# A change to a kernel

A Trainium2 kernel in Tile for eight cores. Each change is traced through the code before it is run; then its result is given, and at the end why.

## The inputs

From the reference program:

~~~python
kernel_name = 'mk_seq_postln_d1_jaxref_r4_309a5f'
~~~

The reference program's inputs, by name, type and shape, before any split over the cores:

~~~text
L0_attn_x: bfloat16 [8, 512, 256]
L0_attn_in_proj_w: bfloat16 [512, 256]
L0_attn_in_proj_b: bfloat16 [512]
L0_attn_conv_w: bfloat16 [256, 1, 4]
L0_attn_conv_b: bfloat16 [256]
L0_attn_bc_w: bfloat16 [32, 256]
L0_attn_bc_b: bfloat16 [32]
L0_attn_dt_w: bfloat16 [256, 256]
L0_attn_dt_b: bfloat16 [256]
L0_attn_A_log: bfloat16 [256, 16]
L0_attn_D: bfloat16 [256]
L0_attn_out_w: bfloat16 [256, 256]
L0_attn_out_b: bfloat16 [256]
L0_attn_ln_g: bfloat16 [256]
L0_attn_ln_b: bfloat16 [256]
L0_ffn_router_weight: bfloat16 [8, 256]
L0_ffn_router_bias: bfloat16 [8]
L0_ffn_gate_up_proj: bfloat16 [8, 1024, 256]
L0_ffn_gate_up_proj_bias: bfloat16 [8, 1024]
L0_ffn_down_proj: bfloat16 [8, 256, 512]
L0_ffn_down_proj_bias: bfloat16 [8, 256]
~~~

## The kernel

This version passes the check below.

~~~python
import math
from contextlib import ExitStack
import concourse.bass as bass
from concourse import mybir
from concourse.masks import make_identity
F = mybir.dt.float32
B = mybir.dt.bfloat16
AF = mybir.ActivationFunctionType
ALU = mybir.AluOpType
ET = mybir.EngineType
T = 512
D = 256
N = 16
E = 8
LIM = 7.0
ALPHA = 1.702
C7 = ALPHA * LIM / (1.0 + math.exp(-ALPHA * LIM))
EPS = 1e-5
G = 4
NG = N // G
CH = 256
CS = (0, 256, 384)
CL = (256, 128, 128)
NC = len(CS)
NU = 16
class Plan:
    SAME = {"D": 0.13, "A": 0.15, "G": 0.1, "P": 0.0, "S": 0.0}
    def __init__(self, free):
        self.free = dict(free)
        self.ops = []
    def op(self, eng, dur, deps, fn, pr, extra=0.0):
        self.ops.append([eng, dur, [d for d in deps if d is not None], fn, pr, extra])
        return len(self.ops) - 1
    def emit(self):
        n = len(self.ops)
        end, ready = [None] * n, [0.0] * n
        left = [len(o[2]) for o in self.ops]
        users = [[] for _ in range(n)]
        for i, o in enumerate(self.ops):
            for d in o[2]:
                users[d].append(i)
        avail = {e: [] for e in self.free}
        for i, o in enumerate(self.ops):
            if left[i] == 0:
                avail[o[0]].append(i)
        order = []
        while len(order) < n:
            best = None
            for e, q in avail.items():
                if q:
                    t = max(self.free[e], min(ready[i] for i in q))
                    if best is None or t < best[0]:
                        best = (t, e)
            t, e = best
            q = avail[e]
            cand = [i for i in q if ready[i] <= t + 1e-9]
            cand.sort(key=lambda i: (self.ops[i][4], i))
            pick = None
            for i in cand:
                o = self.ops[i]
                ok = True
                for h in q:
                    if ready[h] > t and self.ops[h][4] <= 2 and o[4] > 2 and t + o[1] > ready[h] + 0.35 and ready[h] - t < 0.9:
                        ok = False
                        break
                if ok:
                    pick = i
                    break
            if pick is None:
                self.free[e] = min(ready[h] for h in q if ready[h] > t)
                continue
            i = pick
            o = self.ops[i]
            q.remove(i)
            end[i] = t + o[1]
            self.free[e] = end[i]
            order.append((t, len(order), i))
            for u in users[i]:
                lat = (self.SAME[e] if self.ops[u][0] == e else 0.2) + o[5]
                ready[u] = max(ready[u], end[i] + lat)
                left[u] -= 1
                if left[u] == 0:
                    avail[self.ops[u][0]].append(u)
        for t, _, i in sorted(order):
            self.ops[i][3]()
def unit_of(j):
    if j < 8:
        return 0, j % 2, (j // 2) * 4, 4, j == 7
    c, q = 1 + (j - 8) // 4, (j - 8) % 4
    return c, q % 2, (q // 2) * 8, 8, q == 3
def input_shard_spec():
    return {"L0_attn_x": (("core_a", "core_b", "hbm"), None, None)}
def kernel(tc, ins, outs):
    nc = tc.nc
    out = outs[0]
    x = ins["L0_attn_x"][0]
    bc_dram = nc.dram_tensor("bc_scratch", [2 * N, T], B)
    w_dram = nc.dram_tensor("w_scratch", [E, T], B)
    with ExitStack() as st:
        st.enter_context(tc.manual_schedule(engines={ET.SP, ET.PE, ET.Activation, ET.DVE, ET.Pool}))
        cp = st.enter_context(tc.sbuf_pool(name="const", bufs=1))
        wk = st.enter_context(tc.sbuf_pool(name="work", bufs=2))
        pp = st.enter_context(tc.tile_pool(name="ps", bufs=1, space=bass.MemoryType.PSUM))
        def bank(tag, shape, dtype=F, bufs=1):
            return pp.tile(shape, dtype, name=f"b_{tag}", tag=tag, bufs=bufs)
        c0, c1 = slice(0, CH), slice(CH, T)
        nc.scalar.preload_act_table_set("silu_and_others")
        ident = cp.tile([128, 128], B, name="ident")
        make_identity(nc, ident[:])
        xT = cp.tile([128, 2, T], B, name="xT")
        nc.sync.dma_start_transpose(out=xT[:, :, c0], in_=x[c0, :])
        winT = cp.tile([128, 2, D], B, name="winT")
        nc.sync.dma_start_transpose(out=winT[:], in_=ins["L0_attn_in_proj_w"][0:D, :])
        pbh = cp.tile([128, 10], B, name="pbh")
        cw = cp.tile([128, 2, 4], B, name="cw")
        nc.gpsimd.dma_start(out=cw[:], in_=ins["L0_attn_conv_w"][:, 0, :].rearrange("(c p) k -> p c k", p=128))
        nc.gpsimd.dma_start(out=pbh[:, 0:4], in_=ins["L0_attn_in_proj_b"][:].rearrange("(c p) -> p c", p=128))
        nc.gpsimd.dma_start(out=pbh[:, 4:6], in_=ins["L0_attn_conv_b"][:].rearrange("(c p) -> p c", p=128))
        nc.gpsimd.dma_start(out=pbh[:, 6:8], in_=ins["L0_attn_dt_b"][:].rearrange("(c p) -> p c", p=128))
        wdtT = cp.tile([128, 2, D], B, name="wdtT")
        wbcT = cp.tile([128, 2, 2 * N], B, name="wbcT")
        nc.sync.dma_start_transpose(out=wbcT[:], in_=ins["L0_attn_bc_w"][:, :])
        nc.sync.dma_start_transpose(out=wdtT[:], in_=ins["L0_attn_dt_w"][:, :])
        nc.sync.dma_start_transpose(out=xT[:, :, c1], in_=x[c1, :])
        bcb = cp.tile([32, 1], B, name="bcb")
        nc.gpsimd.dma_start(out=bcb[:], in_=ins["L0_attn_bc_b"][:].unsqueeze(1))
        alog = cp.tile([128, 2, N], B, name="alog")
        nc.gpsimd.dma_start(out=alog[:], in_=ins["L0_attn_A_log"][:, :].rearrange("(c p) n -> p c n", p=128))
        nc.gpsimd.dma_start(out=pbh[:, 8:10], in_=ins["L0_attn_D"][:].rearrange("(c p) -> p c", p=128))
        ones = cp.tile([1, 128], B, name="ones")
        nc.vector.memset(ones[:], 1.0)
        mhalf = cp.tile([128, 2], F, name="mhalf")
        nc.vector.memset(mhalf[:], -0.5)
        xs = cp.tile([128, 2, T + 4], B, name="xs", tag="xs")
        nc.vector.memset(xs[:, :, 0:4], 0.0)
        dA0 = cp.tile([128, 2, N, CH], F, name="dA0", tag="dA0")
        dA1 = cp.tile([128, 2, 2, N, 128], F, name="dA1", tag="dA1")
        nc.vector.memset(dA0[:, :, :, 0], 0.0)
        nc.vector.memset(dA1[:, :, :, :, 0], 0.0)
        cwf = cp.tile([128, 2, 4], F, name="cwf")
        nc.vector.tensor_copy(out=cwf[:], in_=cw[:])
        cdiag = cp.tile([128, 2, 4, 128], B, name="cdiag")
        ddiag = cp.tile([128, 2, 128], B, name="ddiag")
        pb = cp.tile([128, 10], F, name="pb")
        def mk_cdiag(m):
            for k in range(4):
                nc.vector.tensor_scalar(out=cdiag[:, m, k, :], in0=ident[:], scalar1=cwf[:, m, k:k + 1], scalar2=None, op0=ALU.mult)
        sg = cp.tile([128, 2, T], B, name="sg")
        xc = cp.tile([128, 2, T], B, name="xc")
        dt = cp.tile([128, 2, T], F, name="dt", tag="dt")
        dtx = cp.tile([128, 2, T], B, name="dtx")
        bcs = cp.tile([32, T], B, name="bcs")
        A = cp.tile([128, 2, N], F, name="A")
        def inp(c, m):
            sl = slice(c * CH, (c + 1) * CH)
            ps = bank("g", [128, CH], bufs=2)
            for k in range(2):
                nc.tensor.matmul(ps[:], lhsT=winT[:, k, m * 128:(m + 1) * 128], rhs=xT[:, k, sl], start=k == 0, stop=k == 1)
            return ps
        def conv(c, m):
            ps = bank("u", [128, CH], bufs=2)
            for k in range(4):
                nc.tensor.matmul(ps[:], lhsT=cdiag[:, m, k, :], rhs=xs[:, m, 1 + k + c * CH:1 + k + (c + 1) * CH], start=k == 0, stop=k == 3)
            return ps
        def xc_evac(c, m, ps):
            nc.scalar.activation(out=xc[:, m, c * CH:(c + 1) * CH], in_=ps[:], func=AF.Silu, bias=pb[:, 4 + m:5 + m])
        def bc_mm(c):
            sl = slice(c * CH, (c + 1) * CH)
            ps = bank("dn", [32, CH])
            for k in range(2):
                nc.tensor.matmul(ps[:], lhsT=wbcT[:, k, :], rhs=xc[:, k, sl], start=k == 0, stop=k == 1)
            return ps
        def bc_evac(c, ps):
            sl = slice(c * CH, (c + 1) * CH)
            nc.vector.tensor_scalar(out=bcs[:, sl], in0=ps[:], scalar1=bcb[:], scalar2=None, op0=ALU.add)
        def dt_mm(c, m, tag):
            sl = slice(c * CH, (c + 1) * CH)
            ps = bank(tag, [128, CH], bufs=2 if tag in "gu" else 1)
            for k in range(2):
                nc.tensor.matmul(ps[:], lhsT=wdtT[:, k, m * 128:(m + 1) * 128], rhs=xc[:, k, sl], start=k == 0, stop=k == 1)
            return ps
        def sp_a(c, m, ps):
            zc = wk.tile([128, CH], F, name=f"zc{m}", tag=f"zc{m}", bufs=1)
            nc.vector.tensor_scalar(out=zc[:], in0=ps[:], scalar1=pb[:, 6 + m:7 + m], scalar2=40.0, op0=ALU.add, op1=ALU.min)
            return zc
        def sp_b(zc):
            nc.scalar.activation(out=zc[:], in_=zc[:], func=AF.Exp)
            nc.scalar.activation(out=zc[:], in_=zc[:], func=AF.Ln, bias=1.0)
        def sp_c(c, m, ps, zc, dtx_too=True):
            sl = slice(c * CH, (c + 1) * CH)
            nc.vector.scalar_tensor_tensor(out=dt[:, m, sl], in0=ps[:], scalar=pb[:, 6 + m:7 + m], in1=zc[:], op0=ALU.add, op1=ALU.max)
            if dtx_too:
                sp_d(c, m)
        def sp_d(c, m):
            sl = slice(c * CH, (c + 1) * CH)
            nc.vector.tensor_mul(out=dtx[:, m, sl], in0=dt[:, m, sl], in1=xc[:, m, sl])
        def exps(c, g, m):
            for i in range(G):
                n = g * G + i
                if c == 0:
                    nc.scalar.activation(out=dA0[:, m, n, 1:CH], in_=dt[:, m, 1:CH], func=AF.Exp, scale=A[:, m, n:n + 1])
                else:
                    nc.scalar.activation(out=dA1[:, :, m, n, 1:128], in_=dt[:, m, CH:T].rearrange("p (c t) -> p c t", c=2)[:, :, 1:128], func=AF.Exp, scale=A[:, m, n:n + 1])
        Bt, Ct = {}, {}
        def load_b(c, g):
            Bt[c, g] = wk.tile([128, G, CH], B, name="Bt", tag="Bt", bufs=4)
            nc.sync.dma_start(out=Bt[c, g][:], in_=bc_dram[g * G:(g + 1) * G, c * CH:(c + 1) * CH].unsqueeze(0).broadcast_to([128, G, CH]))
        def load_c(c, g):
            Ct[c, g] = wk.tile([128, G, CH], B, name="Ct", tag="Ct", bufs=4)
            nc.sync.dma_start(out=Ct[c, g][:], in_=bc_dram[N + g * G:N + (g + 1) * G, c * CH:(c + 1) * CH].unsqueeze(0).broadcast_to([128, G, CH]))
        pi0, pi1 = inp(0, 0), inp(0, 1)
        nc.vector.tensor_copy(out=pb[:, 0:4], in_=pbh[:, 0:4])
        mk_cdiag(0)
        nc.scalar.activation(out=xs[:, 0, 4:4 + CH], in_=pi0[:], func=AF.Identity, bias=pb[:, 0:1])
        nc.vector.tensor_scalar(out=xs[:, 1, 4:4 + CH], in0=pi1[:], scalar1=pb[:, 1:2], scalar2=None, op0=ALU.add)
        mk_cdiag(1)
        nc.vector.tensor_copy(out=pb[:, 4:8], in_=pbh[:, 4:8])
        pc0, pc1 = conv(0, 0), conv(0, 1)
        xc_evac(0, 0, pc0)
        xc_evac(0, 1, pc1)
        nc.scalar.preload_act_table_set("natural_log_exp_and_others")
        nc.scalar.activation(out=A[:], in_=alog[:], func=AF.Exp)
        pi0, pi1 = inp(1, 0), inp(1, 1)
        for m, p in enumerate((pi0, pi1)):
            nc.scalar.activation(out=xs[:, m, 4 + CH:4 + T], in_=p[:], func=AF.Identity, bias=pb[:, m:m + 1])
        pbc = bc_mm(0)
        pd0, pd1 = dt_mm(0, 0, "psy"), dt_mm(0, 1, "accb")
        bc_evac(0, pbc)
        nc.sync.dma_start(out=bc_dram[:, c0], in_=bcs[:, c0])
        z0 = sp_a(0, 0, pd0)
        z1 = sp_a(0, 1, pd1)
        nc.vector.tensor_scalar(out=A[:], in0=A[:], scalar1=-1.0, scalar2=None, op0=ALU.mult)
        sp_b(z0)
        sp_b(z1)
        pbb = []
        for h, tag in enumerate(("acc", "dn")):
            p = bank(tag, [128, 2, CH])
            for i in range(2):
                nc.tensor.matmul(p[:, i, :], lhsT=ident[0:32, 2 * h + i:2 * h + i + 1].broadcast_to([32, 128]), rhs=bcs[:, c0], start=i == 0, stop=i == 1)
            pbb.append(p)
        pc0, pc1 = conv(1, 0), conv(1, 1)
        sp_c(0, 0, pd0, z0)
        sp_c(0, 1, pd1, z1, dtx_too=False)
        hbs = {}
        def pre(j):
            c, m, n0, nn, _ = unit_of(j)
            hb = wk.tile([128, nn, CL[c]], B, name="hb", tag="hb", bufs=6)
            d = dtx[:, m, CS[c]:CS[c] + CL[c]].unsqueeze(1)
            if j == 0:
                for h in range(2):
                    nc.vector.tensor_mul(out=hb[:, 2 * h:2 * h + 2, :], in0=pbb[h][:], in1=d.broadcast_to([128, 2, CL[c]]))
            else:
                o = CS[c] % CH
                for i in range(0, nn, G):
                    nc.gpsimd.tensor_mul(out=hb[:, i:i + G], in0=Bt[CS[c] // CH, (n0 + i) // G][:, :, o:o + CL[c]], in1=d.broadcast_to([128, G, CL[c]]))
            hbs[j] = hb
        pre(0)
        sp_d(0, 1)
        for g in range(NG):
            for m in range(2):
                exps(0, g, m)
        for g in range(NG):
            load_b(0, g)
            load_c(0, g)
        wgT = cp.tile([128, 2, D], B, name="wgT")
        nc.sync.dma_start_transpose(out=wgT[:], in_=ins["L0_attn_in_proj_w"][D:2 * D, :])
        pg = []
        for m in range(2):
            ps = bank("g", [128, T], bufs=2)
            for k in range(2):
                nc.tensor.matmul(ps[:], lhsT=wgT[:, k, m * 128:(m + 1) * 128], rhs=xT[:, k, :], start=k == 0, stop=k == 1)
            pg.append(ps)
        xtok = cp.tile([128, 4, D], B, name="xtok")
        nc.sync.dma_start(out=xtok[:], in_=x.rearrange("(c p) d -> p c d", p=128))
        lnb = cp.tile([128, D], B, name="lnb")
        nc.sync.dma_start(out=lnb[:], in_=ins["L0_attn_ln_b"][:].unsqueeze(0).broadcast_to([128, D]))
        lng = cp.tile([128, D], B, name="lng")
        nc.sync.dma_start(out=lng[:], in_=ins["L0_attn_ln_g"][:].unsqueeze(0).broadcast_to([128, D]))
        woT = cp.tile([128, 2, D], B, name="woT")
        nc.sync.dma_start_transpose(out=woT[:], in_=ins["L0_attn_out_w"][:, :])
        outb = cp.tile([1, D], B, name="outb")
        nc.sync.dma_start(out=outb[:], in_=ins["L0_attn_out_b"][:].unsqueeze(0))
        rb = cp.tile([1, E], B, name="rb")
        nc.sync.dma_start(out=rb[:], in_=ins["L0_ffn_router_bias"][:].unsqueeze(0))
        rw = cp.tile([E, D], B, name="rw")
        nc.sync.dma_start(out=rw[:], in_=ins["L0_ffn_router_weight"][:, :])
        gub = cp.tile([128, 1, 64], B, name="gub")
        nc.sync.dma_start_transpose(out=gub[:], in_=ins["L0_ffn_gate_up_proj_bias"][:, :].rearrange("e (c p) -> (e c) p", p=128))
        dnb = cp.tile([E, D], B, name="dnb")
        nc.sync.dma_start(out=dnb[:], in_=ins["L0_ffn_down_proj_bias"][:, :])
        wgu = []
        wdn = []
        def load_expert(e):
            a = cp.tile([128, 2, 1024], B, name=f"wgu{e}")
            nc.sync.dma_start_transpose(out=a[:], in_=ins["L0_ffn_gate_up_proj"][e, :, :])
            b = cp.tile([128, 4, D], B, name=f"wdn{e}")
            nc.sync.dma_start_transpose(out=b[:], in_=ins["L0_ffn_down_proj"][e, :, :])
            wgu.append(a)
            wdn.append(b)
        for e in range(2):
            load_expert(e)
        hst = [cp.tile([128, 2, N], F, name=f"hst{c}") for c in range(NC - 1)]
        e0 = cp.tile([128, 2, 2, N], F, name="e0")
        psy = {}
        def scan_begin(c):
            p = bank("psy", [128, 2, CL[c]])
            for m in range(2):
                nc.tensor.matmul(p[:, m, :], lhsT=ddiag[:, m, :], rhs=xc[:, m, CS[c]:CS[c] + CL[c]], start=m == 0, stop=False)
            psy[c] = p
        started = set()
        def enter(j):
            c, m, n0, nn, _ = unit_of(j)
            if c > 0 and j not in started:
                nc.vector.tensor_add(out=hbs[j][:, :, 0], in0=hbs[j][:, :, 0], in1=hst[c - 1][:, m, n0:n0 + nn])
            started.add(j)
        def scan(j):
            c, m, n0, nn, last = unit_of(j)
            hb = hbs[j]
            enter(j)
            d = dA0[:, m, n0:n0 + nn] if c == 0 else dA1[:, c - 1, m, n0:n0 + nn]
            nc.vector.tensor_tensor_scan(
                out=hb[:].rearrange("p a b -> p (a b)"), data0=d.rearrange("p a b -> p (a b)"),
                data1=hb[:].rearrange("p a b -> p (a b)"), initial=0.0, op0=ALU.mult, op1=ALU.add)
            if not last and j + 1 in hbs:
                enter(j + 1)
        def carry(c):
            nc.vector.tensor_mul(out=hst[c][:], in0=hst[c][:], in1=e0[:, c])
        def out_of(j):
            c, m, n0, nn, last = unit_of(j)
            hb = hbs.pop(j)
            o = CS[c] % CH
            hc = wk.tile([128, nn, CL[c]], B, name="hc", tag="hc", bufs=3)
            for i in range(0, nn, G):
                nc.vector.tensor_mul(out=hc[:, i:i + G], in0=hb[:, i:i + G], in1=Ct[CS[c] // CH, (n0 + i) // G][:, :, o:o + CL[c]])
            if c < NC - 1:
                nc.vector.tensor_copy(out=hst[c][:, m, n0:n0 + nn], in_=hb[:, :, CL[c] - 1])
            if last and c < NC - 1:
                carry(c)
            for i in range(nn):
                nc.tensor.matmul(psy[c][:, m, :], lhsT=ident[:], rhs=hc[:, i, :], start=False, stop=(last and i == nn - 1))
        xb = cp.tile([128, 4, D], B, name="xb")
        pre(1)
        pre(2)
        pre(3)
        pre(4)
        scan(0)
        nc.vector.tensor_copy(out=pb[:, 8:10], in_=pbh[:, 8:10])
        for m in range(2):
            nc.vector.tensor_scalar(out=ddiag[:, m, :], in0=ident[:], scalar1=pb[:, 8 + m:9 + m], scalar2=None, op0=ALU.mult)
        scan_begin(0)
        nc.scalar.preload_act_table_set("silu_and_others")
        xc_evac(1, 0, pc0)
        xc_evac(1, 1, pc1)
        for m in range(2):
            nc.scalar.activation(out=sg[:, m, :], in_=pg[m][:], func=AF.Silu, bias=pb[:, 2 + m:3 + m])
        for j in range(1, 4):
            if j + 4 < 7:
                pre(j + 4)
            scan(j)
            out_of(j - 1)
        pbc = bc_mm(1)
        pd0, pd1 = dt_mm(1, 0, "acc"), dt_mm(1, 1, "g")
        bc_evac(1, pbc)
        nc.sync.dma_start(out=bc_dram[:, c1], in_=bcs[:, c1])
        z0, z1 = sp_a(1, 0, pd0), sp_a(1, 1, pd1)
        nc.scalar.preload_act_table_set("natural_log_exp_and_others")
        sp_b(z0)
        sp_b(z1)
        pre(7)
        load_b(1, 0)
        load_c(1, 0)
        load_expert(2)
        scan(4)
        out_of(3)
        nc.gpsimd.tensor_add(out=xb[:], in0=xtok[:], in1=lnb[:].unsqueeze(1).broadcast_to([128, 4, D]))
        sp_c(1, 0, pd0, z0)
        sp_c(1, 1, pd1, z1)
        load_b(1, 1)
        load_c(1, 1)
        load_b(1, 2)
        load_expert(3)
        for m in range(2):
            for i in range(2):
                nc.vector.tensor_scalar(out=e0[:, i, m, :], in0=A[:, m, :], scalar1=dt[:, m, CS[1 + i]:CS[1 + i] + 1], scalar2=None, op0=ALU.mult)
        nc.scalar.activation(out=e0[:], in_=e0[:], func=AF.Exp)
        for g in range(NG):
            for m in range(2):
                exps(1, g, m)
        nc.scalar.preload_act_table_set("silu_and_others")
        prw = bank("dn", [128, 2, E], B)
        for k in range(2):
            nc.tensor.transpose(prw[:, k, :], rw[:, k * 128:(k + 1) * 128], ident[0:E, 0:E])
        rwT = cp.tile([128, 2, E], B, name="rwT")
        nc.vector.tensor_copy(out=rwT[:], in_=prw[:])
        gb = cp.tile([128, 64], F, name="gb")
        nc.vector.tensor_scalar(out=gb[:], in0=gub[:, 0, :], scalar1=ALPHA, scalar2=None, op0=ALU.mult)
        ub = cp.tile([128, 64], F, name="ub")
        nc.vector.tensor_scalar(out=ub[:], in0=gub[:, 0, :], scalar1=1.0, scalar2=None, op0=ALU.add)
        scan(5)
        out_of(4)
        pre(8)
        scan(6)
        out_of(5)
        load_c(1, 2)
        load_b(1, 3)
        load_expert(4)
        pre(9)
        pre(10)
        scan(7)
        out_of(6)
        out_of(7)
        load_c(1, 3)
        for e in range(5, E):
            load_expert(e)
        plan = Plan({"D": 51.0, "P": 51.5, "A": 55.9, "G": 51.0, "S": 60.0})
        op = plan.op
        V, PE, SC, GP = nc.vector, nc.tensor, nc.scalar, nc.gpsimd
        X = mybir.AxisListType.X
        tiles = {}
        pre_n, hc_n, mm_n, sb_n = {8: None, 9: None, 10: None}, {}, {}, {}
        carry_n = {0: None}
        hst_n = {1: [], 2: []}
        hcs = {}
        last_scan = None
        yg_n = {}
        def add_unit(j):
            nonlocal last_scan
            c, m, n0, nn, last = unit_of(j)
            pr = 10 + j
            if j not in pre_n:
                def f0(j=j):
                    hbs[j] = wk.tile([128, nn, CL[c]], B, name="hb", tag="hb", bufs=6)
                prev = pre_n.get(j - 1)
                for i in range(0, nn, G):
                    def f(i=i, j=j, f0=f0):
                        if i == 0:
                            f0()
                        o = CS[c] % CH
                        d = dtx[:, m, CS[c]:CS[c] + CL[c]].unsqueeze(1)
                        GP.tensor_mul(out=hbs[j][:, i:i + G], in0=Bt[CS[c] // CH, (n0 + i) // G][:, :, o:o + CL[c]], in1=d.broadcast_to([128, G, CL[c]]))
                    prev = op("G", 1.1, [prev] + hc_n.get(j - 6, []), f, pr)
                pre_n[j] = prev
            def f_enter():
                V.tensor_add(out=hbs[j][:, :, 0], in0=hbs[j][:, :, 0], in1=hst[c - 1][:, m, n0:n0 + nn])
            en = op("D", 0.073, [pre_n[j], carry_n[c - 1]], f_enter, pr - 0.5)
            def f_scan():
                V.tensor_tensor_scan(
                    out=hbs[j][:].rearrange("p a b -> p (a b)"), data0=dA1[:, c - 1, m, n0:n0 + nn].rearrange("p a b -> p (a b)"),
                    data1=hbs[j][:].rearrange("p a b -> p (a b)"), initial=0.0, op0=ALU.mult, op1=ALU.add)
            sc = op("D", 2.18, [en, last_scan], f_scan, pr)
            last_scan = sc
            hs = []
            if c < NC - 1:
                def f_h():
                    V.tensor_copy(out=hst[c][:, m, n0:n0 + nn], in_=hbs[j][:, :, CL[c] - 1])
                hs.append(op("D", 0.071, [sc], f_h, pr - 0.4))
                hst_n[c] += hs
            hh = []
            for i in range(0, nn, G):
                def f(i=i):
                    o = CS[c] % CH
                    if i == 0:
                        hcs[j] = wk.tile([128, nn, CL[c]], B, name="hc", tag="hc", bufs=3)
                    V.tensor_mul(out=hcs[j][:, i:i + G], in0=hbs[j][:, i:i + G], in1=Ct[CS[c] // CH, (n0 + i) // G][:, :, o:o + CL[c]])
                hh.append(op("D", 0.335, [sc, hh[-1] if hh else None, mm_n.get(j - 3)], f, pr - 0.3))
            hc_n[j] = hh + hs
            def f_mm():
                for i in range(nn):
                    PE.matmul(psy[c][:, m, :], lhsT=ident[:], rhs=hcs[j][:, i, :], start=False, stop=(last and i == nn - 1))
            mm_n[j] = op("P", 0.53, hh + [sb_n[c], mm_n.get(j - 1)], f_mm, 4)
            if last and c < NC - 1:
                carry_n[c] = op("D", 0.1, hst_n[c], lambda: carry(c), 1)
        x1s, x1Ts, wTs, wbs, accs = {}, {}, {}, {}, {}
        x1T_n, wb_n, fb_n, x1_n = {}, {}, {}, {}
        dn_free = None
        def add_ln(c, src, deps, key, pr):
            tt = CL[c] // 128
            ag = []
            mvr = {}
            def f_mv():
                mvr["mv"] = wk.tile([128, tt, 2], F, name=key, tag=key)
            for jj in range(tt):
                def f(jj=jj):
                    if jj == 0:
                        f_mv()
                    mvr[jj] = wk.tile([128, 6], F, name="bs", tag="bs", bufs=4)
                    V.bn_stats(out=mvr[jj][:], in_=src()[:, jj, :])
                def f2(jj=jj):
                    V.bn_aggr(out=mvr["mv"][:, jj, :], in_=mvr[jj][:])
                a = op("D", 0.331, deps(jj) + ag[-1:], f, pr)
                ag.append(op("D", 0.075, [a], f2, pr))
            def f_r():
                mvr["r"] = wk.tile([128, tt], F, name="r", tag="r", bufs=3)
                V.tensor_scalar(out=mvr["r"][:], in0=mvr["mv"][:, :, 1], scalar1=EPS, scalar2=None, op0=ALU.add)
            def f_p():
                GP.tensor_tensor(out=mvr["r"][:], in0=mvr["r"][:], in1=mhalf[:, 0:tt], op=ALU.pow)
            r = op("D", 0.07, ag, f_r, pr)
            p = op("G", 0.664 if tt == 2 else 0.5, [r], f_p, pr)
            return mvr, ag, p
        def add_mid(c):
            nonlocal dn_free
            L, t0 = CL[c], CS[c] // 128
            tt = L // 128
            sl = slice(CS[c], CS[c] + L)
            big = tt == 2
            t = {}
            yg = []
            for m in range(2):
                def f(m=m):
                    if m == 0:
                        t["yg"] = wk.tile([128, 2, L], B, name="yg", tag="yg", bufs=1)
                    V.tensor_mul(out=t["yg"][:, m, :], in0=psy[c][:, m, :], in1=sg[:, m, sl])
                yg.append(op("D", 0.335 if big else 0.2, [mm_n.get((7, 11, 15)[c])] + yg[-1:], f, 0))
            yg_n[c] = yg
            def f_a():
                t["ps"] = bank("dn", [128, tt, D])
                for j in range(tt):
                    PE.matmul(t["ps"][:, j, :], lhsT=ident[:], rhs=xtok[:, t0 + j, :], start=j == 0, stop=False)
                    PE.matmul(t["ps"][:, j, :], lhsT=ones[:], rhs=outb[:], start=False, stop=False)
            def f_b():
                for j in range(tt):
                    for k in range(2):
                        PE.matmul(t["ps"][:, j, :], lhsT=t["yg"][:, k, j * 128:(j + 1) * 128], rhs=woT[:, k, :], start=False, stop=j == tt - 1 and k == 1)
            a = op("P", 0.3 * tt, [dn_free], f_a, 1)
            b = op("P", 0.3 * tt, yg + [a], f_b, 0)
            if c + 1 < NC:
                sb_n[c + 1] = op("P", 0.26, yg + [b], lambda: scan_begin(c + 1), 2)
            m1, ag1, p1 = add_ln(c, lambda: t["ps"], lambda jj: [b], "mv1", 0)
            z1, z2 = [], []
            for j in range(tt):
                def f(j=j):
                    if j == 0:
                        t["z1"] = wk.tile([128, tt, D], B, name="z1", tag="z1", bufs=1)
                    V.scalar_tensor_tensor(out=t["z1"][:, j, :], in0=t["ps"][:, j, :], scalar=m1["mv"][:, j, 0:1], in1=lng[:], op0=ALU.subtract, op1=ALU.mult)
                z1.append(op("D", 0.396, [ag1[j]] + z1[-1:], f, 0.5))
            for j in range(tt):
                def f(j=j):
                    if j == 0:
                        t["z2"] = wk.tile([128, tt, D], F, name="z2", tag="z2", bufs=1)
                    V.scalar_tensor_tensor(out=t["z2"][:, j, :], in0=t["z1"][:, j, :], scalar=m1["r"][:, j:j + 1], in1=xb[:, t0 + j, :], op0=ALU.mult, op1=ALU.add)
                z2.append(op("D", 0.396, [p1, z1[j]] + z2[-1:], f, 0))
            m2, ag2, p2 = add_ln(c, lambda: t["z2"], lambda jj: [z2[jj]], "mv2", 0)
            x1, tp = [], []
            for j in range(tt):
                def f(j=j):
                    if j == 0:
                        x1s[c] = wk.tile([128, tt, D], B, name="x1", tag="x1")
                    V.tensor_scalar(out=x1s[c][:, j, :], in0=t["z2"][:, j, :], scalar1=m2["mv"][:, j, 0:1], scalar2=m2["r"][:, j:j + 1], op0=ALU.subtract, op1=ALU.mult)
                def f2(j=j):
                    if j == 0:
                        t["pt"] = bank("dn", [128, 2, L], B)
                    for k in range(2):
                        PE.transpose(t["pt"][:, k, j * 128:(j + 1) * 128], x1s[c][:, j, k * 128:(k + 1) * 128], ident[:])
                x1.append(op("D", 0.323, [p2] + x1[-1:], f, 0))
                tp.append(op("P", 0.2, [x1[j]] + z1 + tp[-1:], f2, 0))
            def f():
                x1Ts[c] = wk.tile([128, 2, L], B, name="x1T", tag="x1T")
                V.tensor_copy(out=x1Ts[c][:], in_=t["pt"][:])
            xt = op("D", 0.33 if big else 0.2, tp, f, 0)
            x1T_n[c] = xt
            def f():
                t["pl"] = bank("dn", [128, tt, E])
                for j in range(tt):
                    for k in range(2):
                        PE.matmul(t["pl"][:, j, :], lhsT=x1Ts[c][:, k, j * 128:(j + 1) * 128], rhs=rwT[:, k, :], start=k == 0, stop=False)
                    PE.matmul(t["pl"][:, j, :], lhsT=ones[:], rhs=rb[:], start=False, stop=True)
            o = op("P", 0.1 * tt, [xt], f, 1)
            def f():
                t["lg"] = wk.tile([128, tt, E], F, name="lg", tag="lg")
                V.tensor_copy(out=t["lg"][:], in_=t["pl"][:])
            o = lgn = op("D", 0.081, [o], f, 1)
            mx = []
            for j in range(tt):
                def f(j=j):
                    if j == 0:
                        t["srt"] = wk.tile([128, tt, 8], F, name="srt", tag="srt")
                    V.max(out=t["srt"][:, j, :], in_=t["lg"][:, j, :])
                mx.append(op("D", 0.077, [lgn] + mx[-1:], f, 1))
            def f():
                t["msk"] = wk.tile([128, tt, E], F, name="msk", tag="msk")
                V.tensor_tensor(out=t["msk"][:], in0=t["lg"][:], in1=t["srt"][:, :, 3:4].broadcast_to([128, tt, E]), op=ALU.is_ge)
            mk = op("D", 0.085, mx, f, 1)
            def f():
                V.tensor_tensor(out=t["lg"][:], in0=t["lg"][:], in1=t["srt"][:, :, 0:1].broadcast_to([128, tt, E]), op=ALU.subtract)
            o = op("D", 0.085, [mk], f, 1)
            def f():
                t["th"] = wk.tile([128, tt, E], F, name="th", tag="th")
                SC.activation(out=t["th"][:], in_=t["lg"][:], func=AF.Tanh, scale=0.5)
            th = op("A", 0.107, [o], f, 1)
            def f():
                t["dn"] = wk.tile([128, tt, E], F, name="den", tag="den")
                V.tensor_scalar(out=t["dn"][:], in0=t["th"][:], scalar1=-1.0, scalar2=1.0, op0=ALU.mult, op1=ALU.add)
            o = op("D", 0.077, [th], f, 1)
            o = op("D", 0.12, [o], lambda: V.reciprocal(out=t["dn"][:], in_=t["dn"][:]), 1)
            o = op("D", 0.085, [o], lambda: V.scalar_tensor_tensor(out=t["dn"][:], in0=t["th"][:], scalar=1.0, in1=t["dn"][:], op0=ALU.add, op1=ALU.mult), 1)
            o = op("D", 0.085, [o], lambda: V.tensor_mul(out=t["dn"][:], in0=t["dn"][:], in1=t["msk"][:]), 1)
            def f():
                t["sm"] = wk.tile([128, tt], F, name="sm", tag="sm")
                V.reduce_sum(out=t["sm"][:], in_=t["dn"][:], axis=X)
            o = op("D", 0.085, [o], f, 1)
            o = op("D", 0.081, [o], lambda: V.reciprocal(out=t["sm"][:], in_=t["sm"][:]), 1)
            def f():
                t["wtb"] = wk.tile([128, tt, E], B, name="wtb", tag="wtb")
                V.tensor_tensor(out=t["wtb"][:], in0=t["dn"][:], in1=t["sm"][:].unsqueeze(2).broadcast_to([128, tt, E]), op=ALU.mult)
            o = op("D", 0.085, [o], f, 1)
            def f():
                t["pw"] = bank("dn", [E, L], B)
                for j in range(tt):
                    PE.transpose(t["pw"][:, j * 128:(j + 1) * 128], t["wtb"][:, j, :], ident[:])
            o = op("P", 0.07 * tt, [o, lgn], f, 1)
            def f():
                wTs[c] = wk.tile([E, L], B, name="wT", tag="wT", bufs=1)
                V.tensor_copy(out=wTs[c][:], in_=t["pw"][:])
            wt = op("D", 0.198 if big else 0.13, [o, fb_n.get(c - 1)], f, 1)
            def f():
                nc.sync.dma_start(out=w_dram[:, sl], in_=wTs[c][:])
            st_ = op("S", 0.4, [wt], f, 1, 1.8)
            def f():
                wbs[c] = cp.tile([128, E, L], B, name=f"wb{c}", tag=("wb", "dt", "xs")[c])
                t["pb"] = bank("dn", [128, 2, L])
                for i in range(2):
                    PE.matmul(t["pb"][:, i, :], lhsT=ident[0:E, i:i + 1].broadcast_to([E, 128]), rhs=wTs[c][:], start=i == 0, stop=i == 1)
            o = op("P", 0.14 * tt, [wt], f, 1)
            w01 = op("A", 0.478 if big else 0.26, [o], lambda: SC.copy(out=wbs[c][:, 0:2, :], in_=t["pb"][:]), 1)
            dn_free = w01
            def f():
                nc.sync.dma_start(out=wbs[c][:, 2:E, :], in_=w_dram[2:E, sl].unsqueeze(0).broadcast_to([128, E - 2, L]))
            w27 = op("S", 0.4, [st_, o], f, 1, 3.0)
            wb_n[c] = (w01, w27)
            def f():
                accs[c] = acc = bank("accb" if c == 1 else "acc", [128, tt, D])
                for j in range(tt):
                    PE.matmul(acc[:, j, :], lhsT=ident[:], rhs=x1s[c][:, j, :], start=j == 0, stop=False)
                    PE.matmul(acc[:, j, :], lhsT=wTs[c][:, j * 128:(j + 1) * 128], rhs=dnb[:], start=False, stop=False)
            fb_n[c] = op("P", 0.27 * tt, [wt] + mine_n.get(c - 2, []), f, 3)
        su = {}
        ev_prev = {"u": [], "g": []}
        last_pe = None
        ew2_n, down_n = {}, {}
        mine_n, mines = {}, {}
        def add_step(k, u_dve, w_dve):
            nonlocal last_pe
            c, e = divmod(k, E)
            L = CL[c]
            tt = L // 128
            nf = 512 // L
            pr = 5 + k * 0.01
            uu, gg = [], []
            banks = {}
            for h in range(4 // nf):
                for tag, base in (("u", 512), ("g", 0)):
                    def f(h=h, tag=tag, base=base):
                        p = banks[tag, h] = bank(tag, [128, nf, L], bufs=2)
                        for q in range(nf):
                            f_ = h * nf + q
                            for i in range(2):
                                PE.matmul(p[:, q, :], lhsT=wgu[e][:, i, base + f_ * 128:base + (f_ + 1) * 128], rhs=x1Ts[c][:, i, :], start=q == 0 and i == 0, stop=q == nf - 1 and i == 1)
                    old = ev_prev[tag][-2] if len(ev_prev[tag]) >= 2 else []
                    mmn = last_pe = op("P", 0.54, [x1T_n[c], last_pe] + old, f, pr)
                    ev = []
                    def tile_of(i, k=k):
                        if k not in su:
                            su[k] = (wk.tile([128, 4, L], B, name="s", tag="s", bufs=4), wk.tile([128, 4, L], B, name="u", tag="u", bufs=3))
                        return su[k][i]
                    old = [ew2_n.get(k - 3)] + down_n.get(k - 4, [])
                    if tag == "u" and u_dve:
                        def f(h=h):
                            b = ub[:, e * 8 + 4 + h * nf:e * 8 + 4 + (h + 1) * nf].unsqueeze(2).broadcast_to([128, nf, L])
                            V.tensor_add(out=tile_of(1)[:, h * nf:(h + 1) * nf, :], in0=banks["u", h][:], in1=b)
                        ev.append(op("D", 0.6, [mmn] + old, f, pr - 0.5))
                    else:
                        for q in range(nf):
                            def f(h=h, tag=tag, q=q):
                                f_ = h * nf + q
                                if tag == "u":
                                    SC.activation(out=tile_of(1)[:, f_, :], in_=banks[tag, h][:, q, :], func=AF.Identity, bias=ub[:, e * 8 + 4 + f_:e * 8 + 5 + f_])
                                else:
                                    SC.activation(out=tile_of(0)[:, f_, :], in_=banks[tag, h][:, q, :], func=AF.Silu, bias=gb[:, e * 8 + f_:e * 8 + f_ + 1], scale=ALPHA)
                            ev.append(op("A", 0.358 if tt == 2 else 0.254, [mmn] + old, f, pr))
                    ev_prev[tag].append(ev)
                    (uu if tag == "u" else gg).extend(ev)
            parts = [slice(0, 4)] if k < NC * E - 1 else [slice(0, 2), slice(2, 4)]
            ee = []
            for fs in parts:
                n = fs.stop - fs.start
                sc = n / 4 * tt / 2
                ux = uu if u_dve else uu[fs]
                def f(fs=fs):
                    u = su[k][1]
                    V.tensor_scalar(out=u[:, fs], in0=u[:, fs], scalar1=LIM + 1.0, scalar2=1.0 - LIM, op0=ALU.min, op1=ALU.max)
                cu = op("D", 0.07 + 0.265 * sc, ux, f, pr)
                def f(fs=fs, n=n):
                    u = su[k][1]
                    (V if w_dve else GP).tensor_mul(out=u[:, fs], in0=u[:, fs], in1=wbs[c][:, e, :].unsqueeze(1).broadcast_to([128, n, L]))
                wm = op("D" if w_dve else "G", 0.07 + (0.535 if w_dve else 2.0) * sc, [cu, wb_n[c][0 if e < 2 else 1]], f, pr)
                def f(fs=fs):
                    s = su[k][0]
                    V.tensor_scalar(out=s[:, fs], in0=s[:, fs], scalar1=C7, scalar2=1.0 / ALPHA, op0=ALU.min, op1=ALU.mult)
                cs = op("D", 0.07 + 0.265 * sc, gg[fs], f, pr)
                def f(fs=fs):
                    s, u = su[k]
                    V.tensor_mul(out=s[:, fs], in0=s[:, fs], in1=u[:, fs])
                ee.append(op("D", 0.07 + 0.535 * sc, [wm, cs], f, pr - 0.3))
            ew2_n[k] = ee[-1]
            dd = []
            for f_ in range(4):
                def f(f_=f_):
                    for j in range(tt):
                        PE.matmul(accs[c][:, j, :], lhsT=su[k][0][:, f_, j * 128:(j + 1) * 128], rhs=wdn[e][:, f_, :], start=False, stop=(e == E - 1 and f_ == 3 and j == tt - 1))
                dd.append(op("P", 0.132 * tt, [ee[f_ * len(ee) // 4], fb_n[c], dd[-1] if dd else (down_n[k - 1][-1] if e else None)], f, pr - 0.2))
            down_n[k] = dd
        def add_fin(c):
            tt = CL[c] // 128
            dd = down_n[c * E + E - 1]
            pr = 3 if c < NC - 1 else 0
            m3, ag3, p3 = add_ln(c, lambda: accs[c], lambda jj: dd[-1:], "mv3", pr)
            mine_n[c] = []
            for j in range(tt):
                def f(j=j):
                    if j == 0:
                        mines[c] = wk.tile([128, tt * D], B, name="mine", tag="mine", bufs=1)
                    V.tensor_scalar(out=mines[c][:, j * D:(j + 1) * D], in0=accs[c][:, j, :], scalar1=m3["mv"][:, j, 0:1], scalar2=m3["r"][:, j:j + 1], op0=ALU.subtract, op1=ALU.mult)
                mine_n[c].append(op("D", 0.452, [p3] + mine_n[c][-1:], f, pr))
            op("G", 0.1, mine_n[c], lambda: fin_c(c), pr)
        def fin_c(c):
            tt = CL[c] // 128
            every = cp.tile([128, 8, tt * D], B, name=f"every{c}", tag=("dA0", "dA1", "dA0")[c])
            with tc.collective(replica_groups=[list(range(8))], shared_outs=[every[:]], sems=1) as cc:
                (recv,) = cc.sems
                inc = cc.remote_dma_broadcast_einops(every[:], mines[c][:], remote_sem=recv, repeat="R p f -> S p R f")
                cc.wait_inc(recv, inc, acquire=[every[:]])
            for r in range(8):
                nc.sync.dma_start(out=out[r, CS[c]:CS[c] + CL[c], :].rearrange("(c p) d -> p c d", p=128), in_=every[:, r, :].rearrange("p (c d) -> p c d", c=tt))
        add_mid(0)
        for j in range(8, 12):
            add_unit(j)
        add_mid(1)
        for j in range(12, 16):
            add_unit(j)
        for k in range(0, 8):
            add_step(k, False, False)
        add_fin(0)
        for k in range(8, 16):
            add_step(k, False, False)
        add_fin(1)
        add_mid(2)
        for k in range(16, 24):
            add_step(k, k < 23, k >= 22)
        add_fin(2)
        plan.emit()
~~~

## The check

Each version is built for the chip and then run in the instruction-level simulator with its race detector on. The run must end, and the outputs must be finite and agree with the reference within bounds. A version can fail by a data race, a semaphore race, a deadlock, NaN or inf, wrong values, a read of memory that it has not written, or a refusal by the build. The simulator fills memory that was never written with NaN and refuses most reads of bytes that still belong to an earlier tile. Tile gives a tile its slot at its first write; tiles of one tag take their slots in the order in which the code first writes them, while other ready work may be reordered; a deadlock over slots is found when the kernel is built. The race detector takes semaphore waits and drains, with what follows from them, as order. Queue order serves between TensorE's matmuls and transposes, except in the row-tile case below; on another engine it does not order a compute instruction's write after an earlier compute instruction's read, whatever the distance. It also counts as data races, when nothing orders them, two engines on one PSUM bank and 32-partition quadrant, reads included; two matmuls from different row tiles of one tiling mode into one bank and quadrant; and two Pool instructions in which different Q7 cores both read or both write the same 16 partitions, the cores being counted from each operand's start partition. A wait on an engine's compute instruction covers its earlier compute instructions. Most reads of SBUF or PSUM bytes last written under another tensor's name are refused, padding included.

## Change 1, to the kernel above

~~~diff
--- before.py
+++ after.py
@@ -29,60 +29,60 @@
         self.free = dict(free)
         self.ops = []
     def op(self, eng, dur, deps, fn, pr, extra=0.0):
-        self.ops.append([eng, dur, [d for d in deps if d is not None], fn, pr, extra])
+        return self.alt({eng: (dur, pr)}, deps, lambda e: fn(), extra)
+    def alt(self, engs, deps, fn, extra=0.0):
+        self.ops.append([engs, [d for d in deps if d is not None], fn, extra])
         return len(self.ops) - 1
     def emit(self):
-        n = len(self.ops)
-        end, ready = [None] * n, [0.0] * n
-        left = [len(o[2]) for o in self.ops]
+        ops, free = self.ops, self.free
+        n = len(ops)
+        ready = [0.0] * n
+        left = [len(o[1]) for o in ops]
         users = [[] for _ in range(n)]
-        for i, o in enumerate(self.ops):
-            for d in o[2]:
+        for i, o in enumerate(ops):
+            for d in o[1]:
                 users[d].append(i)
-        avail = {e: [] for e in self.free}
-        for i, o in enumerate(self.ops):
+        avail = {e: [] for e in free}
+        def add(i):
+            for e in ops[i][0]:
+                avail[e].append(i)
+        for i in range(n):
             if left[i] == 0:
-                avail[o[0]].append(i)
+                add(i)
+        def backlog(e, t, pr):
+            return max(0.0, free[e] - t) + sum(ops[h][0][e][0] for h in avail[e] if ready[h] <= t + 0.3 and ops[h][0][e][1] <= pr)
         order = []
         while len(order) < n:
-            best = None
-            for e, q in avail.items():
-                if q:
-                    t = max(self.free[e], min(ready[i] for i in q))
-                    if best is None or t < best[0]:
-                        best = (t, e)
-            t, e = best
+            t, e = min((max(free[e], min(ready[i] for i in q)), e) for e, q in avail.items() if q)
             q = avail[e]
             cand = [i for i in q if ready[i] <= t + 1e-9]
-            cand.sort(key=lambda i: (self.ops[i][4], i))
+            cand.sort(key=lambda i: (ops[i][0][e][1], i))
             pick = None
             for i in cand:
-                o = self.ops[i]
-                ok = True
-                for h in q:
-                    if ready[h] > t and self.ops[h][4] <= 2 and o[4] > 2 and t + o[1] > ready[h] + 0.35 and ready[h] - t < 0.9:
-                        ok = False
-                        break
-                if ok:
-                    pick = i
-                    break
+                dur, pr = ops[i][0][e]
+                if pr > 2 and any(t < ready[h] < t + 0.9 and ops[h][0][e][1] <= 2 and t + dur > ready[h] + 0.35 for h in q):
+                    continue
+                if any(d2 < dur and backlog(e2, t, p2) < dur for e2, (d2, p2) in ops[i][0].items() if e2 != e):
+                    continue
+                pick = i
+                break
             if pick is None:
-                self.free[e] = min(ready[h] for h in q if ready[h] > t)
+                free[e] = min([ready[h] for h in q if ready[h] > t] + [t + 0.1])
                 continue
             i = pick
-            o = self.ops[i]
-            q.remove(i)
-            end[i] = t + o[1]
-            self.free[e] = end[i]
-            order.append((t, len(order), i))
+            for e2 in ops[i][0]:
+                avail[e2].remove(i)
+            end = t + ops[i][0][e][0]
+            free[e] = end
+            order.append((t, len(order), i, e))
             for u in users[i]:
-                lat = (self.SAME[e] if self.ops[u][0] == e else 0.2) + o[5]
-                ready[u] = max(ready[u], end[i] + lat)
+                lat = (self.SAME[e] if list(ops[u][0]) == [e] else 0.2) + ops[i][3]
+                ready[u] = max(ready[u], end + lat)
                 left[u] -= 1
                 if left[u] == 0:
-                    avail[self.ops[u][0]].append(u)
-        for t, _, i in sorted(order):
-            self.ops[i][3]()
+                    add(u)
+        for t, _, i, e in sorted(order):
+            ops[i][2](e)
 def unit_of(j):
     if j < 8:
         return 0, j % 2, (j // 2) * 4, 4, j == 7
@@ -416,6 +416,7 @@
         op = plan.op
         V, PE, SC, GP = nc.vector, nc.tensor, nc.scalar, nc.gpsimd
         X = mybir.AxisListType.X
+        EN = {"D": V, "G": GP}
         tiles = {}
         pre_n, hc_n, mm_n, sb_n = {8: None, 9: None, 10: None}, {}, {}, {}
         carry_n = {0: None}
@@ -457,12 +458,12 @@
                 hst_n[c] += hs
             hh = []
             for i in range(0, nn, G):
-                def f(i=i):
+                def f(e, i=i):
                     o = CS[c] % CH
-                    if i == 0:
+                    if j not in hcs:
                         hcs[j] = wk.tile([128, nn, CL[c]], B, name="hc", tag="hc", bufs=3)
-                    V.tensor_mul(out=hcs[j][:, i:i + G], in0=hbs[j][:, i:i + G], in1=Ct[CS[c] // CH, (n0 + i) // G][:, :, o:o + CL[c]])
-                hh.append(op("D", 0.335, [sc, hh[-1] if hh else None, mm_n.get(j - 3)], f, pr - 0.3))
+                    EN[e].tensor_mul(out=hcs[j][:, i:i + G], in0=hbs[j][:, i:i + G], in1=Ct[CS[c] // CH, (n0 + i) // G][:, :, o:o + CL[c]])
+                hh.append(plan.alt({"D": (0.335, pr - 0.3), "G": (1.1, pr - 0.3)}, [sc, mm_n.get(j - 3)], f))
             hc_n[j] = hh + hs
             def f_mm():
                 for i in range(nn):
@@ -551,12 +552,12 @@
                         t["pt"] = bank("dn", [128, 2, L], B)
                     for k in range(2):
                         PE.transpose(t["pt"][:, k, j * 128:(j + 1) * 128], x1s[c][:, j, k * 128:(k + 1) * 128], ident[:])
-                x1.append(op("D", 0.323, [p2] + x1[-1:], f, 0))
+                x1.append(op("D", 0.323, [p2, fb_n.get(c - 2)] + x1[-1:], f, 0))
                 tp.append(op("P", 0.2, [x1[j]] + z1 + tp[-1:], f2, 0))
             def f():
                 x1Ts[c] = wk.tile([128, 2, L], B, name="x1T", tag="x1T")
                 V.tensor_copy(out=x1Ts[c][:], in_=t["pt"][:])
-            xt = op("D", 0.33 if big else 0.2, tp, f, 0)
+            xt = op("D", 0.33 if big else 0.2, tp + [up_last.get(c - 2)], f, 0)
             x1T_n[c] = xt
             def f():
                 t["pl"] = bank("dn", [128, tt, E])
@@ -636,8 +637,10 @@
         su = {}
         ev_prev = {"u": [], "g": []}
         last_pe = None
+        up_last = {}
         ew2_n, down_n = {}, {}
         mine_n, mines = {}, {}
+        UPR = 30
         def add_step(k, u_dve, w_dve):
             nonlocal last_pe
             c, e = divmod(k, E)
@@ -670,15 +673,21 @@
                         ev.append(op("D", 0.6, [mmn] + old, f, pr - 0.5))
                     else:
                         for q in range(nf):
-                            def f(h=h, tag=tag, q=q):
+                            def f(en, h=h, tag=tag, q=q):
                                 f_ = h * nf + q
-                                if tag == "u":
+                                if tag == "g":
+                                    SC.activation(out=tile_of(0)[:, f_, :], in_=banks[tag, h][:, q, :], func=AF.Silu, bias=gb[:, e * 8 + f_:e * 8 + f_ + 1], scale=ALPHA)
+                                elif en == "A":
                                     SC.activation(out=tile_of(1)[:, f_, :], in_=banks[tag, h][:, q, :], func=AF.Identity, bias=ub[:, e * 8 + 4 + f_:e * 8 + 5 + f_])
                                 else:
-                                    SC.activation(out=tile_of(0)[:, f_, :], in_=banks[tag, h][:, q, :], func=AF.Silu, bias=gb[:, e * 8 + f_:e * 8 + f_ + 1], scale=ALPHA)
-                            ev.append(op("A", 0.358 if tt == 2 else 0.254, [mmn] + old, f, pr))
+                                    V.tensor_scalar(out=tile_of(1)[:, f_, :], in0=banks[tag, h][:, q, :], scalar1=ub[:, e * 8 + 4 + f_:e * 8 + 5 + f_], scalar2=None, op0=ALU.add)
+                            al = {"A": (0.358 if tt == 2 else 0.254, pr)}
+                            if tag == "u":
+                                al["D"] = (0.392 if tt == 2 else 0.26, UPR)
+                            ev.append(plan.alt(al, [mmn] + old, f))
                     ev_prev[tag].append(ev)
                     (uu if tag == "u" else gg).extend(ev)
+            up_last[c] = last_pe
             parts = [slice(0, 4)] if k < NC * E - 1 else [slice(0, 2), slice(2, 4)]
             ee = []
             for fs in parts:
@@ -689,10 +698,10 @@
                     u = su[k][1]
                     V.tensor_scalar(out=u[:, fs], in0=u[:, fs], scalar1=LIM + 1.0, scalar2=1.0 - LIM, op0=ALU.min, op1=ALU.max)
                 cu = op("D", 0.07 + 0.265 * sc, ux, f, pr)
-                def f(fs=fs, n=n):
+                def f(en, fs=fs, n=n):
                     u = su[k][1]
-                    (V if w_dve else GP).tensor_mul(out=u[:, fs], in0=u[:, fs], in1=wbs[c][:, e, :].unsqueeze(1).broadcast_to([128, n, L]))
-                wm = op("D" if w_dve else "G", 0.07 + (0.535 if w_dve else 2.0) * sc, [cu, wb_n[c][0 if e < 2 else 1]], f, pr)
+                    EN[en].tensor_mul(out=u[:, fs], in0=u[:, fs], in1=wbs[c][:, e, :].unsqueeze(1).broadcast_to([128, n, L]))
+                wm = plan.alt({"D": (0.07 + 0.535 * sc, pr), "G": (0.07 + 2.0 * sc, pr)}, [cu, wb_n[c][0 if e < 2 else 1]], f)
                 def f(fs=fs):
                     s = su[k][0]
                     V.tensor_scalar(out=s[:, fs], in0=s[:, fs], scalar1=C7, scalar2=1.0 / ALPHA, op0=ALU.min, op1=ALU.mult)
~~~

### Trace

1. The hunks, in order.
- `Plan`: `op` becomes a wrapper on `alt`, where an op may name several engines. `emit` picks the engine and passes its letter to the function. No memory is touched.
- `EN = {"D": V, "G": GP}`.
- `add_unit`: each `hc` multiply may go to DVE or Pool, the chain between the two halves is dropped, and the `hc` tile is made by whichever half is emitted first (tag `hc`, 3 slots).
- `add_mid`: `x1` also waits on `fb_n.get(c - 2)` and `xt` on `up_last.get(c - 2)` (tags `x1`, `x1T`, 2 slots).
- `up_last`, `UPR`: new names.
- `add_step`: the u evacuation may go to ACT or DVE (PSUM tag `u`, SBUF tag `u`), and the `wm` multiply to DVE or Pool.

2. Do the new function signatures bind properly? `op` wraps `lambda e: fn()`, so closures such as `def f(h=h)` still get no positional argument. The alternatives are `def f(e, i=i)`, `def f(en, h=h, tag=tag, q=q)` and `def f(en, fs=fs, n=n)`. In `add_unit` no expert index is shadowed. In `add_step` the engine is `en`, so `wgu[e]`, `ub[:, e * 8 ...]` and `wbs[c][:, e, :]` keep the expert. Each call makes its own `banks`, and `tile_of` binds `k=k`.

3. Does `emit` end, and in a legal order? An op enters every queue in its dict when `left` reaches 0, and on a pick it leaves them all. A slower engine declines only if `d2 < dur` and the other has little backlog; the faster engine never declines for that reason. With no pick, `free[e]` moves at most 0.1 and always forward. A user's `ready` is at least `end + lat`, and durations are positive, so sorting by `t` puts every producer first. The emitted program is a topological order of the plan.

4. The two `hc` halves, for j = 8. `hh` holds two alternatives, deps `[sc, mm_n.get(5)]`, the latter None. The first emitted finds `8 not in hcs` and makes the tile; the other writes the other half, `hcs[j][:, i:i + G]`, disjoint. `f_mm` depends on all of `hh`, so the matmuls read both halves. Tile traces the accesses and makes the cross-engine waits.

5. Is `hb` reused too soon without the chain? `pre` of j = 14 depends on `hc_n.get(8)`, which is `hh + hs`, both halves listed separately plus the carry copy. Middle case j = 11 asks for `hc_n.get(5)`, absent, but `out_of(5)` was emitted earlier. Last case j = 15 waits on `hc_n[9]`. Each holds.

6. Can `hc` tiles be made out of order? Now `hh` becomes ready 0.2 after the scan instead of 0.13, so scan j+1 may go first on DVE. Pool then sees a DVE backlog of at least about 2.1, above 1.1, and takes `hh(j)` itself. Both queues sort by priority, lower j first. Pool could decline `hh(j)` and accept `hh(j+1)` only if both units' halves wait together with DVE nearly free. A scan of 2.18 between units, with Pool free to take two 1.1 halves, makes that narrow. In order, 8, 9, 10 fill three slots and 11 waits on `mm_n[8]`. The exact simulated times cannot be formed by hand; a small risk stays.

7. The u bank is now read by two engines. A bank is `[128, nf, L]` fp32 with nf·L = 512, so 2 KiB, one bank; q = 0 on ACT and q = 1 on DVE would hit the same quadrants. The Trainium skill on PSUM says even two reads collide there. Does anything order them? The pool is a Tile pool, and Tile serializes any same-bank pair of two engines within one tensor, reads included. All slices come from the one tile `banks[tag, h]`. The cost is time only.

8. Bank reuse: `old = ev_prev[tag][-2]` lists every evacuation of the bank two turns back, whatever engine ran it, so the third matmul group comes after both readers.

9. Legality: the DVE form is `V.tensor_scalar` from fp32 PSUM with a `[128,1]` fp32 scalar `ub[:, ...]`, out bf16 SBUF. The Trainium skill allows VectorE one PSUM tensor input. Values match ACT Identity plus bias. Pool's `tensor_mul` reads only SBUF (`hb`, `Ct`, `u`, `wbs`), so its ban on PSUM is not touched. All operands start at partition 0, so each Q7 core keeps its own 16 partitions.

10. The u and s slots. u(k) waits on `ew2_n.get(k - 3)` (3 slots), s(k) on `down_n.get(k - 4)` (4 slots). Can u(k+1) be written before u(k)? A bank's q ops become ready together and DVE sorts `(30, i)`; apart from the test on `pr > 2`, it can decline u(k) only when ACT's backlog is below 0.392, that is when a single one is left, and then u(k) already has a first write. Order holds. s is written first by g evacuations, ACT only, sorted by k.

11. Mid(2) may now come before the first chunk's experts end. Tag `x1` has 2 slots: x1(2) takes x1(0)'s, whose readers are the transposes and `fb_n[0]`; the new dep covers the latter. x1T(2) takes x1T(0)'s, read by up and gate matmuls of k = 0..7 and the router matmul; `up_last[0]` is the last of k = 7. `add_mid(2)` is called after steps 0..15, so the key exists. For c = 0 and 1, `.get` gives None.

12. Single-slot tags in that earlier mid(2): `z1`, `z2`, bank `dn`. Its op `a` waits on `dn_free`, the w01 of mid(1), which follows x1(1), so mid(1)'s tiles are finished. `yg`(2) needs mm 15, behind `sb_n[2]`, behind b(1), the reader of yg(1). `wT`(2) waits on `fb_n[1]`; `acc`(2) waits on `mine_n[0]`, set by `add_fin(0)`. While pt holds `dn` waiting on step 7, no step uses `dn`: no cycle.

13. `every1` takes the slot of `dA1`, and no plan dep ties `fin_c(1)` to scan 15. Does the move of `wm` to DVE delay scans (priority 18 to 25 against 5)? Per c = 0 step DVE carries about 0.34 + 0.61 + 0.34 + 0.61 = 1.9, while PE needs about 4·0.54 + 4·0.26 = 3.2. That leaves 1.3 for eight steps and about 0.9 for the next eight, near 18, plus the gaps in both mids, against 8·2.2 for scans, with Pool taking many `hc` halves. Fin(1) comes only after step 15's downs and a layer norm. u evacuations at 30 rank below scans. Scan 15 should come earlier, though the margin is not formed exactly.

14. `wm` on DVE: deps `cu` and `wb_n[c][0 if e < 2 else 1]` unchanged, and `ew2` follows `wm` and `cs`. For k = 16..22 `u_dve` still uses the whole bank on DVE, `ux = uu`.

15. Weighing: no certain fault. The riskiest new access is ACT and DVE reading one u bank, closed by Tile's same-bank ordering within the one tile `banks[tag, h]`. Next come slot orders left to the simulated schedule, `hc` and `dA1`, which would show as a deadlock at build. The forecast is a pass.

Verdict before the run: it passes the check (chance of passing: 80 in 100).

### Result

The version passed the check.

## Why change 1 passed

A near version deadlocked:

~~~text
concourse.bass_interp.DeadlockException: Deadlock detected!
Tile x1T_1125 (needed by I-1126, InstTensorCopy from kernel.py::558) is waiting for a slot of tag 'x1T' (without tag= or offset=, a tile's tag is its name) of pool 'work' (bufs=2); all of that tag's slots are held by x1T_639, x1T_884.
If the tiles on a line above must be live at the same time, raise bufs= for their tag or give some of them another tag.
Core 0, ins I-1129, InstMatmult from kernel.py::565 deadlocked waiting for instruction I-1126, InstTensorCopy from kernel.py::558 to complete in instruction I-1129
[cut]
~~~

From that version to this one (the hunks that bear on the fault; 4 others are left out):

~~~diff
--- before.py
+++ after.py
@@ -427,5 +428,5 @@
             nonlocal last_scan
             c, m, n0, nn, last = unit_of(j)
-            pr = 4 + j * 0.01
+            pr = 10 + j
             if j not in pre_n:
                 def f0(j=j):
@@ -552,10 +553,10 @@
                     for k in range(2):
                         PE.transpose(t["pt"][:, k, j * 128:(j + 1) * 128], x1s[c][:, j, k * 128:(k + 1) * 128], ident[:])
-                x1.append(op("D", 0.323, [p2] + x1[-1:], f, 0))
+                x1.append(op("D", 0.323, [p2, fb_n.get(c - 2)] + x1[-1:], f, 0))
                 tp.append(op("P", 0.2, [x1[j]] + z1 + tp[-1:], f2, 0))
             def f():
                 x1Ts[c] = wk.tile([128, 2, L], B, name="x1T", tag="x1T")
                 V.tensor_copy(out=x1Ts[c][:], in_=t["pt"][:])
-            xt = op("D", 0.33 if big else 0.2, tp, f, 0)
+            xt = op("D", 0.33 if big else 0.2, tp + [up_last.get(c - 2)], f, 0)
             x1T_n[c] = xt
             def f():
@@ -637,6 +638,8 @@
         ev_prev = {"u": [], "g": []}
         last_pe = None
+        up_last = {}
         ew2_n, down_n = {}, {}
         mine_n, mines = {}, {}
+        UPR = 30
         def add_step(k, u_dve, w_dve):
             nonlocal last_pe
@@ -671,13 +674,19 @@
                     else:
                         for q in range(nf):
-                            def f(h=h, tag=tag, q=q):
+                            def f(en, h=h, tag=tag, q=q):
                                 f_ = h * nf + q
-                                if tag == "u":
+                                if tag == "g":
+                                    SC.activation(out=tile_of(0)[:, f_, :], in_=banks[tag, h][:, q, :], func=AF.Silu, bias=gb[:, e * 8 + f_:e * 8 + f_ + 1], scale=ALPHA)
+                                elif en == "A":
                                     SC.activation(out=tile_of(1)[:, f_, :], in_=banks[tag, h][:, q, :], func=AF.Identity, bias=ub[:, e * 8 + 4 + f_:e * 8 + 5 + f_])
                                 else:
-                                    SC.activation(out=tile_of(0)[:, f_, :], in_=banks[tag, h][:, q, :], func=AF.Silu, bias=gb[:, e * 8 + f_:e * 8 + f_ + 1], scale=ALPHA)
-                            ev.append(op("A", 0.358 if tt == 2 else 0.254, [mmn] + old, f, pr))
+                                    V.tensor_scalar(out=tile_of(1)[:, f_, :], in0=banks[tag, h][:, q, :], scalar1=ub[:, e * 8 + 4 + f_:e * 8 + 5 + f_], scalar2=None, op0=ALU.add)
+                            al = {"A": (0.358 if tt == 2 else 0.254, pr)}
+                            if tag == "u":
+                                al["D"] = (0.392 if tt == 2 else 0.26, UPR)
+                            ev.append(plan.alt(al, [mmn] + old, f))
                     ev_prev[tag].append(ev)
                     (uu if tag == "u" else gg).extend(ev)
+            up_last[c] = last_pe
             parts = [slice(0, 4)] if k < NC * E - 1 else [slice(0, 2), slice(2, 4)]
             ee = []
~~~

The place that could break is the third write to tag `x1T`, which has two slots. Chunk 2's copy needs chunk 0's slot, still read by the up and gate matmuls of steps 0 to 7. The line that keeps it right is `tp + [up_last.get(c - 2)]`: `up_last[0]` is the last such matmul of step 7, and the `last_pe` chain puts the others before it. The copy is therefore emitted after every read that must free the slot.

The near version has `tp` alone, and `pr = 4 + j * 0.01`, which ranks scans ahead of the steps at `5 + k * 0.01`, so mid(2) comes early. Its message shows x1T_1125 waiting while x1T_639 and x1T_884 hold both slots, and PE's I-1129 waiting on copy I-1126. Likely the remaining chunk 0 matmuls stood behind I-1129 on PE; that part of the message is cut.

The rule comes from the message and the check: a tile waits at its first write until a slot is released. The kernel before the change has no such dependency. There `pr = 10 + j` kept scans behind the steps, a protection by planned timing only. The new version keeps that priority and adds the edge; the edge with the old priority is not run.

On a chip. No chip run of this version is shown, and a pass in the simulator leaves that open.

The trace in hindsight. Step 11 decided it: it names both tags, their last readers and the new dependencies. Step 15 ranks the shared u bank as riskiest, which is not where the near version broke.

Step 13's "about 0.9 for the next eight, near 18" does not follow from its own measure, DVE against PE. With the weight multiply on DVE, as in its 1.9, a chunk 1 step takes about 1.08 on DVE against 1.61 on PE, leaving 0.53; the sum is about 14.9, below 8·2.2 = 17.6. 0.9 fits only with that multiply on Pool, or if ACT sets the pace with its eight evacuations, 8·0.254 = 2.03, which the step does not count.

Step 10 is false in "only when ACT's backlog is below 0.392" for chunks 1 and 2, where it is 0.26; its conclusion stands.

Step 3 is false in "`free[e]` moves at most 0.1": it moves to at most 0.1 past `t`, and `t` may already lie beyond `free[e]`. Its "declines only if" also leaves out the test on `pr > 2`, which can make any engine decline. That the loop goes forward stands.

The pass settles the open doubts of steps 6 and 13, on slot order and `dA1`, for this plan.

To carry over. When a planner emits the order for manually scheduled engines, check for each rotating tag that the write reusing a slot depends on the last reader of the tile that many turns back, since planned priority alone protects it only by timing.
